# A change to a kernel

A Trainium2 kernel in raw Bass. Each change is traced through the code before it is run; then its result is given, and at the end why.

## The inputs

From the reference program:

~~~python
kernel_name = 'mk_gnn_preln_d4_gnn_r32_470e0b'
~~~

The reference program's inputs, by name, type and shape:

~~~text
x: float32 [3125, 128]
src: int32 [53125]
dst: int32 [53125]
edge_attr_2: float32 [53125, 2]
edge_weight: float32 [53125]
L0_gnn_mW1: float32 [258, 128]
L0_gnn_mb1: float32 [128]
L0_gnn_mW2: float32 [128, 128]
L0_gnn_mb2: float32 [128]
L0_gnn_uW1: float32 [256, 128]
L0_gnn_ub1: float32 [128]
L0_gnn_uW2: float32 [128, 128]
L0_gnn_ub2: float32 [128]
L0_gnn_gamma: float32 [128]
L0_gnn_beta: float32 [128]
L1_gnn_W1: float32 [128, 128]
L1_gnn_b1: float32 [128]
L1_gnn_W2: float32 [128, 128]
L1_gnn_b2: float32 [128]
L2_gnn_W: float32 [128, 128]
L2_gnn_bias: float32 [128]
~~~

## The kernel

This version passes the check below. Parts that the changes do not touch are left out, as marked.

~~~python
import concourse.bass as bass
from concourse import mybir
from contextlib import ExitStack
def gnn_kernel(nc, x_in, src_in, dst_in, ea_in, ew_in, mW1, mb1, mW2, mb2, uW1, ub1, uW2, ub2,
               gamma, beta, W1, b1, W2, b2, W3, b3, out):
    fp32, bf16 = mybir.dt.float32, mybir.dt.bfloat16
    i32, u32, u8 = mybir.dt.int32, mybir.dt.uint32, mybir.dt.uint8
    fp32r = mybir.dt.float32r
    ALU = mybir.AluOpType
    ACT = mybir.ActivationFunctionType
    AX = mybir.AxisListType
    N, D = x_in.shape
# ... lines 13 to 15 left out
    NT = -(-N // 128)
    NP = NT * 128
# ... lines 18 to 20 left out
    PARTS = 3
# ... lines 22 to 32 left out
    GROUPS = 7
    NBLK = GROUPS * 128
    STEPS = NP // 32
    CB = 8
    NW = CB // 2
    KCOLS = 4 * NT
# ... lines 39 to 41 left out
    assert KBASE + KCOLS < 0 and NBLK >= 8 * STEPS
    LAG = 4
    assert STEPS + LAG == NQ
    PIECES = [[t, t + 1] for t in range(0, NT - 3, 2)] + [list(range(NT - 3, NT))]
    NPC = len(PIECES)
    IN_SWEEP = NPC - 1
    PW = 256
# ... lines 49 to 63 left out
    win_tab = nc.dram_tensor("edge_windows", [ROWS16, 256], i32).ap()
    dst_row = nc.dram_tensor("dst_row", [NQ, QE], bf16).ap()
    ea_rows = nc.dram_tensor("ea_rows", [2, NQ * QE], fp32).ap()
    cnt_tab = nc.dram_tensor("count_blocks", [STEPS, 128, 32 * NT], u8).ap()
    w_tab = nc.dram_tensor("weight_blocks", [STEPS, 128, 32 * NT], fp32).ap()
    deg_tab = nc.dram_tensor("degrees", [4, 4 * NBLK], fp32).ap()
# ... lines 70 to 72 left out
    with ctx:
        def sb(name, shape, dt=fp32):
            return ctx.enter_context(nc.sbuf_tensor(name, shape, dt))
        def sem(name):
            return ctx.enter_context(nc.semaphore(name))
# ... lines 78 to 92 left out
        sd = sb("sd", [128, NT])
        rs = sb("rs", [128, NT])
        nb = sb("nb", [128, NT])
        rs2 = sb("rs2", [128, NT])
        nb2 = sb("nb2", [128, NT])
        rs3 = sb("rs3", [128, NT])
        nb3 = sb("nb3", [128, NT])
        rest = sb("rest", [128, 2, 4 * D])
        cnt_p = rest[0:1, :, :].rearrange("p k e -> p (k e)")
        g3 = sb("g3", [128, NT, D])
        deg = sb("deg", [128, 2, NT])
        deg_r = sb("deg_r", [NT, 2, 128])
        dv = sb("dv", [128, 6, NT])
        DINV2, DINV3, D09, SELF3, T0_, T1_ = range(6)
        ident = sb("ident", [128, 128])
        iota = sb("iota", [128, 128])
        pio = sb("pio", [128, 1])
        pio_i = sb("pio_i", [128, 1], i32)
        eps = sb("eps", [128, 1])
        iota_k = sb("iota_k", [128, KCOLS, 2], bf16)
        iota_l = sb("iota_l", [128, 128, 2], bf16)
        thr = sb("thr", [128, GROUPS])
        zerob = sb("zerob", [128, 512], bf16)
        onesr = sb("onesr", [128, 128])
        ones = onesr[:, 0:1]
        w_m1 = sb("w_m1", [128, 2, D])
        w_m2 = sb("w_m2", [128, D])
        w_u1 = sb("w_u1", [128, 2, D])
        w_u2 = sb("w_u2", [128, D])
        w_11 = sb("w_11", [128, D])
        w_12 = sb("w_12", [128, D])
        w_3 = sb("w_3", [128, D])
        cols = sb("cols", [128, 2])
        npio = sb("npio", [128, 1])
        bc = sb("bc", [128, 6, D])
        B_U2, B_GA, B_BE, B_L1, B_L1B, B_L2 = range(6)
        idx = sb("idx", [128, NQ, 4], u32)
# ... lines 130 to 138 stand in the diff
        last16 = sb("last16", [128, 33])
        prev_i = sb("prev_i", [128, 2], i32)
        prev_f = sb("prev_f", [128, 1])
        c16 = sb("c16", [128, GROUPS])
        sidx = sb("sidx", [128, GROUPS], u32)
        whole = sb("whole", [128, 2])
        whole1 = sb("whole1", [1, 4])
        flag_i = sb("flag_i", [1, 1], i32)
        degw = sb("degw", [128, 4, GROUPS, 4])
        NWT = 17
        CON = 13
        RING = 3
        with nc.sbuf_tensor("wide_room", [128, RING * UC * 32 * NT // 2], fp32r) as wide_room:
            pass
        room = sb("room", [128, RING * UC * 32 * NT // 2])
        at = [0]
        def carve(words):
            at[0] += words
            assert at[0] <= RING * UC * 32 * NT // 2
            return room[:, at[0] - words:at[0]]
        GS, QS, TS, RS, OS, OUTS, SETS = 6, 6, 4, 3, 3, 4, 3
        LEAD = 4
        mov_w = carve(SETS * (1 + PARTS) * NW * KCOLS)
        sta_w = carve(SETS * NW * 128)
        wout_w = carve(OUTS * 32 * NT)
        carve(9600 - at[0])
        G = carve(GS * 4 * D).rearrange("p (k c d) -> p k c d", k=GS, c=4)
        Qr = carve(QS * D).rearrange("p (k d) -> p k d", k=QS)
        sT = carve(TS * QE).rearrange("p (k e) -> p k e", k=TS)
        row_bc = carve(TS * QE // 2).bitcast(bf16).rearrange("p (k e) -> p k e", k=TS)
        off_row = carve(QE).bitcast(bf16).rearrange("p (k e) -> p k e", k=2)
        cnt_w = carve(OUTS * 32 * NT // 4)
        carve(17920 - at[0])
        agg_flat = carve(2 * PW)
        inv_p = carve(3 * PW)
        g3_flat = g3[:, :, :].rearrange("p t d -> p (t d)")
        R = g3_flat[:, 0:RS * 4 * D].rearrange("p (k c d) -> p k c d", k=RS, c=4)
        oh = g3_flat[:, RS * 4 * D:RS * 4 * D + OS * QE].rearrange("p (k c n) -> p k c n", k=OS, c=4)
        agg = agg_flat.rearrange("p (k e) -> p k e", k=2)
        mov = mov_w.bitcast(bf16).rearrange("p (s a i c t) -> p s a i c t", s=SETS, a=1 + PARTS, i=NW, t=2)
        sta = sta_w.bitcast(bf16).rearrange("p (s i n t) -> p s i n t", s=SETS, i=NW, t=2)
# ... lines 180 to 189 left out
        dst_l = ST[0:NQ, 0:HALO].bitcast(i32)
        src_l = ST[0:NQ, HALO:2 * HALO].bitcast(i32)
# ... lines 192 to 194 left out
        early = room[:, 0:at[0]]
        dst_r = early[0:NQ, 0:QE]
        pw = early[0:NQ, QE:QE + 2 * HALO].rearrange("p (e f) -> p e f", f=2)
        pw_i = early[0:NQ, QE:QE + 2 * HALO].bitcast(i32)
        AT = QE + 2 * HALO
        ea_l = early[0:NQ, AT:AT + 2 * QE]
        ea_r = early[0:NQ, AT + 2 * QE:AT + 4 * QE].rearrange("p (i e) -> p i e", i=2)
        dst_b = early[0:NQ, AT + 4 * QE:AT + 4 * QE + QE // 2].bitcast(bf16)
        assert AT + 5 * QE <= 2 * NW * (KCOLS * (1 + PARTS) + 128) + 3 * 32 * NT
        Pst = G
        WE = GROUPS * 128
        win = pair[:, 0:2 * WE].rearrange("p (g e f) -> p g e f", g=GROUPS, f=2)
        win_i = pair[:, 0:2 * WE].bitcast(i32).rearrange("p (g e f) -> p g e f", g=GROUPS, f=2)
        def temp(n):
            return pair[:, (2 + n) * WE:(3 + n) * WE]
        def by_block(a):
            return a.rearrange("p (g e) -> p g e", g=GROUPS)
        Dd, T_a, T_b, T_c, T_d = (temp(n) for n in range(5))
        less = by_block(T_d)[:, :, 0:32]
        NCH = 4 * NQ
        wat = [0]
        def again(words):
            wat[0] += words
            return room[:, wat[0] - words:wat[0]]
        z_iota = again(NP)
        z_oh = again(NP)
        z_G = again(2 * D).rearrange("p (k d) -> p k d", k=2)
        z_R = again(D)
        z_dsti = again(NCH).bitcast(i32)
        z_dstf = again(NCH)
        z_w = again(NCH)
        z_ea = again(2 * NCH).rearrange("p (c i) -> p c i", i=2)
        z_ix = again(2).bitcast(u32)
        z_wc = again(2 * D).rearrange("p (i d) -> p i d", i=2)
        z_mb = again(D)
        z_st = again(2 * 4 * D).rearrange("p (k c) -> p k c", k=2)
        assert wat[0] <= RING * UC * 16 * NT
        ps = ctx.enter_context(nc.psum_tensor("ps", [128, 8 * 512], fp32))
        def bank(j, n=512):
# ... lines 234 to 239 stand in the diff
        def dense_bank(j):
            return j if j else 7
        def P_row(j):
            return (Pst[:, j, :, :] if j < GS else R[:, 0, :, :]).rearrange("p t d -> p (t d)")
        s_con = sem("constants_made_then_counts_widened_by_pool")
        s_pad = sem("padding_made")
        s_dst = sem("dst_loaded")
        s_src = sem("src_loaded")
        s_w = sem("weights_of_edges_loaded")
        s_ea = sem("ea_loaded")
        s_xc = [sem(f"x_loaded_{k}") for k in range(3)]
        s_wt = sem("weights_loaded")
        s_q125 = sem("window_tail_loaded")
        s_dve = sem("dve_chain")
        s_act = sem("act_chain")
        s_pool = sem("pool_chain")
        s_lst = sem("first_counts_loaded")
        s_prev = sem("dst_before_quad_loaded")
        s_of = sem("quad_of_block")
        s_lg = sem("last_dst_in_psum")
        s_pk = sem("edges_packed")
        s_pst = sem("edge_windows_stored")
        s_sidx = sem("windows_known")
        s_win = sem("windows_gathered")
        s_dr = sem("dst_in_window")
        s_drs = sem("dst_row_stored")
        s_eap = sem("ea_split")
        s_eas = sem("ea_rows_stored")
        s_srcf = sem("src_as_float")
        s_edT = sem("edges_transposed")
        s_edE = sem("edges_by_column")
        s_unp = sem("windows_unpacked")
        s_kmm = sem("keys_transposed")
        s_kev = sem("keys_read")
        s_wp = sem("weight_parts")
        s_whole = sem("edges_counted")
        s_fmm = sem("flag_summed")
        s_flag = sem("flag_known")
        s_zero = sem("sums_zeroed")
        s_deg = sem("degrees_by_block")
        s_dst4 = sem("degrees_stored")
        s_dld = sem("degrees_loaded")
        s_degT = sem("degrees_by_node")
        s_rb = sem("bias_of_sums")
        s_dv = sem("degree_factors")
        s_x0 = sem("h0_and_x_biased")
        LN = range(5)
        s_var = [sem(f"ln{n}_variance") for n in LN]
        s_root = [sem(f"ln{n}_root") for n in LN]
        s_norm = [sem(f"ln{n}_scale") for n in LN]
        s_rows = [sem(f"ln{n}_rows") for n in LN]
        STAGES = ["T0", "P", "Q", "A", "U", "V", "T1", "O1", "T2", "O2", "O3"]
        mm = {n: sem(f"{n}_done") for n in STAGES}
        ev = {n: sem(f"{n}_read") for n in STAGES}
        s_pt = sem("p_rows_stored")
        s_gat = [sem(f"gathered_{k}") for k in range(GS)]
        s_row = [sem(f"dst_spread_{k}") for k in range(TS // 2)]
        s_ear = [sem(f"ea_placed_{k}") for k in range(TS // 2)]
        s_sT = sem("window_rows_ready")
        s_off = sem("rows_off_ready")
        s_oh = sem("onehot_ready")
        s_Qmm = sem("q_window_in_psum")
        s_Qr = sem("q_window_ready")
        s_pre = sem("messages_in_psum")
        s_R = sem("messages_ready")
# ... lines 305 to 310 stand in the diff
        s_cst = [sem(f"counts_stored_{k}") for k in range(OUTS // 2)]
        s_wst = [sem(f"weights_stored_{k}") for k in range(OUTS // 2)]
        s_sc = sem("sums_scaled")
        s_hi = sem("parts_hi")
        s_wa = sem("counts_widened_by_act")
        s_wd = sem("counts_widened_by_dve")
        s_lo = sem("parts_lo")
        s_ld = [sem(f"piece_degrees_then_chunk_loaded_{k}") for k in range(RING)]
        s_den = {s: sem(f"dense_{s}") for s in (1, 2, 3)}
        s_acc = {s: sem(f"sums_read_{s}") for s in (1, 2, 3)}
        s_bias = sem("own_rows")
        s_fin = sem("out_rows")
        s_out = sem("out_stored")
        z_set = sem("again_constants")
        z_ld = sem("again_edges_loaded")
        z_qst = sem("again_q_stored")
        z_kst = sem("again_rows_stored")
        z_turn = sem("again_turns")
        z_ixs = sem("again_indices")
        z_gat = {s: sem(f"again_gathered_{s}") for s in (1, 2, 3, 4)}
        z_rdy = sem("again_rows_ready")
        z_mm = sem("again_summed")
        z_step = sem("again_message_steps")
        z_acc = sem("again_sums_read")
        z_deg = sem("again_degrees")
        block = ctx.enter_context(nc.Block())
        def pipeline(*stages):
            for step in range(NC + max(lag for lag, stage in stages)):
                for lag, stage in stages:
                    if 0 <= step - lag < NC:
                        stage(step - lag)
        def width(j):
            return 128 * len(TILES[j])
        def tiles_of(a, j):
            return a[:, TILES[j][0]:TILES[j][-1] + 1, :]
        def part_of(a, j):
            return a[:, 512 * j:512 * j + width(j)]
# ... lines 348 to 352 left out
        def tiles_at(ts):
            return slice(ts[0], ts[-1] + 1)
        def cols_at(ts):
            return slice(128 * ts[0], 128 * (ts[-1] + 1))
# ... lines 357 to 364 left out
        def stored_blocks():
            return 16 * (STEPS // OUTS)
        ORDER = {1: [0, 1, 2, 3, 5, 6, 7, 4] + list(range(8, GROUPS_1)), 3: list(range(GROUPS_1))}
        place = {s: {m: n for n, m in enumerate(ORDER[s])} for s in ORDER}
# ... lines 369 to 373 left out
        def widened(s, m):
            by = widener(s, m)
            of = [(1, n) for n in ORDER[1] if widener(1, n) == by] + [(3, n) for n in ORDER[3] if widener(3, n) == by]
            at = of.index((s, m)) + 1
            return WIDE_SEM[by], (CON if by == "POOL" else 0) + at
# ... lines 379 to 392 left out
        def chunk_steps(j):
            return UC * j, min(UC, STEPS - UC * j)
        LOADS = [(1, j, 0) for j in range(1, NC)]
        LOADS += [(2, j, half) for j in range(NC) for half in range(2)][:2 * NC - 1]
# ... lines 397 to 405 left out
        def load_degrees(eng, r):
            if r == 0:
                eng.wait_ge(s_dst4, 64)
            else:
                eng.dma_start(invb, deg_tab[2:3, 0:NP].to_broadcast([128, NP])).then_inc(s_dld, 16)
                eng.dma_start(aggT, deg_tab[3:4, 0:NP].to_broadcast([128, NP])).then_inc(s_dld, 16)
            for k in range(2):
                eng.dma_start(deg_r[:, k, :], deg_tab[k, 0:NP].rearrange("(t p) -> t p", p=128)).then_inc(s_dld, 16)
        def inv_of(g):
            at = PW * (g % 3) if g < IN_SWEEP else 0
            return inv_p[:, at:at + 128 * len(PIECES[g])]
        def cnt_of(g):
            at = PW * (g % 3) if g < IN_SWEEP else 0
            return cnt_p[:, at:at + 128 * len(PIECES[g])]
        @block.sync
        def _(sp):
# ... lines 422 to 456 left out
            def piece_degrees(g):
                n, k = 128 * len(PIECES[g]), g % 3
                at = cols_at(PIECES[g])
                if g >= 3:
                    sp.wait_ge(ev["A"], g - 2 if g < IN_SWEEP else IN_SWEEP)
                sp.dma_start(inv_of(g), deg_tab[2:3, at].to_broadcast([128, n])).then_inc(s_ld[k], 16)
                sp.dma_start(cnt_of(g), deg_tab[0:1, at]).then_inc(s_ld[k], 16)
# ... lines 464 to 472 left out
            for slot, v in ((B_U2, ub2), (B_GA, gamma), (B_BE, beta), (B_L1, b1), (B_L1B, b2), (B_L2, b3)):
                loads.append((bc[:, slot, :], v.rearrange("(a d) -> a d", a=1).to_broadcast([128, D])))
# ... lines 475 to 516 left out
            def load_weights(j, half):
                u0 = UC * j + UC // 2 * half
                c = min(UC // 2, STEPS - u0)
                n = 2 * j + half
# ... lines 521 to 530 left out
                sp.dma_start(ring_w[n % 3][:, 0:c, :, :].rearrange("p u h c -> p u (h c)"),
                             w_tab[u0:u0 + c, :, :].rearrange("u p c -> p u c")).then_inc(landed(2, j, half)[0], 16)
            sp.wait_ge(s_wmm, 2 * STEPS)
# ... lines 534 to 537 left out
            for n, (s, j, half) in enumerate(LOADS):
# ... lines 539 to 543 left out
                if s == 2:
                    load_weights(j, half)
# ... lines 546 to 556 left out
            def store_out(r):
                for j, tiles in enumerate(TILES):
# ... lines 559 to 571 left out
            with sp.Else():
# ... lines 573 to 576 left out
                for i in range(2):
                    sp.dma_start(z_wc[:, i, :], mW1[2 * D + i:2 * D + i + 1, :].to_broadcast([128, D])).then_inc(z_ld, 16)
                sp.dma_start(z_mb, mb1.rearrange("(a d) -> a d", a=1).to_broadcast([128, D])).then_inc(z_ld, 16)
# ... lines 580 to 611 left out
        def _(pool):
            links = [0]
            def link(ins):
                links[0] += 1
                ins.then_inc(s_pool, 1)
                pool.wait_ge(s_pool, links[0])
# ... lines 618 to 630 left out
            def normed_rows(j):
                pool.wait_ge(s_norm[0], j + 1)
                for t in TILES[j]:
                    last = pool.tensor_scalar(h[:, t, :], x[:, t, :], rs[:, t:t + 1], nb[:, t:t + 1], ALU.mult, ALU.add)
                last.then_inc(s_rows[0], 1)
            count_up(T_c, [[4, NBLK]]).then_inc(s_con, 1)
            for j in range(2):
                normed_rows(j)
            pool.wait_ge(s_w, 48)
            pool.tensor_copy(pw[:, :, 1], w_l).then_inc(s_pk, 1)
            for j in range(2, NC):
                normed_rows(j)
            count_up(npio[:, :], [[0, 1]], step=-1).then_inc(s_con, 1)
            count_up(iota_k[:, :, :], [[1, KCOLS], [0, 2]], base=KBASE).then_inc(s_con, 1)
            count_up(iota_l[:, :, :], [[1, 128], [0, 2]]).then_inc(s_con, 1)
            pool.memset(zerob[:, :], 0.0).then_inc(s_con, 1)
            pool.wait_ge(s_ea, 48)
            pool.tensor_copy(ea_r, ea_l.rearrange("p (e i) -> p i e", i=2)).then_inc(s_eap, 1)
            def rows_at(to, table, at):
                return pool.indirect_dma_start(to, None, table, bass.IndirectOffsetOnAxis(ap=at, axis=0))
            pool.wait_ge(s_edE, 1)
            pool.wait_ge(s_pt, 16 * NC)
            for q in range(NQ):
                if q >= GS:
                    pool.wait_ge(s_pre, q - GS + 1)
                for c in range(4):
                    rows_at(G[:, q % GS, c, :], P_tab, idx[:, q, c:c + 1]).then_inc(s_gat[q % GS], 16)
                if q == 2:
                    pool.wait_ge(s_pst, 32)
                    pool.wait_ge(s_sidx, 1)
                    for g in range(GROUPS):
                        rows_at(win_i[:, g, :, :].rearrange("p e f -> p (e f)"), win_tab, sidx[:, g:g + 1])\
                            .then_inc(s_win, 16)
            def widen_group(s, m):
                widen(pool, s, m, pool.tensor_copy).then_inc(s_con, 1)
            def lo_part(j):
                pool.wait_ge(s_hi, NPC + j + 1)
                pool.tensor_tensor(tiles_of(Hr[:, :, 1, :], j), tiles_of(g3, j), tiles_of(hi_read, j), ALU.subtract)\
                    .then_inc(s_lo, 1)
            pool.wait_ge(s_oh, NQ)
            pool.wait_ge(s_bop, STEPS)
            widen_group(1, 0)
            pool.wait_ge(s_pre, NQ)
            widen_group(1, 1)
            widen_group(1, 2)
            for k in range(OUTS // 2):
                pool.wait_ge(s_cst[k], stored_blocks())
            for m in (3, 5, 6, 7, 4):
                widen_group(1, m)
            for m in range(8, GROUPS_1):
                if widener(1, m) == "POOL":
                    widen_group(1, m)
            for j in range(4):
                lo_part(j)
            pool.wait_ge(s_den[1], GROUPS_1)
            widen_group(3, 0)
            pool.wait_ge(s_den[2], 2 * NC - 3)
            widen_group(3, 1)
            pool.wait_ge(s_den[2], 2 * NC - 2)
            widen_group(3, 2)
            widen_group(3, 3)
            lo_part(4)
            for m in range(4, GROUPS_1):
                if widener(3, m) == "POOL":
                    widen_group(3, m)
            pool.wait_ge(s_flag, 1)
            flag = pool.value_load(flag_i[0:1, 0:1], min_val=0, max_val=1)
            with pool.If(flag > 0):
                pool.sem_inc(z_set, 1)
            with pool.Else():
                pool.wait_ge(s_out, 16 * NC)
                count_up(z_iota, [[1, NP]]).then_inc(z_set, 1)
                pool.wait_ge(z_ld, 16 * NLOADS)
                flat_idx = idx[:, :, :].rearrange("p q c -> p (q c)")
                for s in (1, 2, 3, 4):
                    if s == 1:
                        pool.wait_ge(z_qst, 16 * NC)
                        pool.wait_ge(s_pt, 32 * NC)
                    else:
                        pool.wait_ge(z_kst, 16 * (s - 1))
                    with pool.Fori(0, NCH) as c:
# ... lines 712 to 720 left out
        def _(act):
            links = [0]
            def link(ins):
                links[0] += 1
                ins.then_inc(s_act, 1)
                act.wait_ge(s_act, links[0])
# ... lines 727 to 731 left out
            for n, (tile, array, arrived) in enumerate(edges_in):
# ... lines 733 to 743 left out
            def rows(n, r, to, func, source=None, parts=TILES):
                def stage(j):
                    act.wait_ge(s_norm[n], seen(n, r, j))
                    for k, t in enumerate(parts[j]):
# ... lines 748 to 803 left out
            def half_of(weighed, hh):
                cols_of = block_out(hh)[:, :, KCOLS * weighed:KCOLS * weighed + KCOLS]
                return cols_of.rearrange("p b (h w) -> p b h w", w=4), slice(16 * hh, 16 * hh + 16)
            def read_blocks(u, hh):
                act.wait_ge(s_wmm, 2 * u + hh + 1)
                if u >= OUTS and hh == 0:
                    act.wait_ge(s_cst[u // 2 % (OUTS // 2)], 16 * (u // OUTS))
                of, at16 = half_of(0, hh)
                act.activation(cnt_out[:, u % OUTS, :, at16].rearrange("p h (b w) -> p b h w", w=4), of, ACT.Copy)\
                    .then_inc(s_cev, 1)
                if u >= OUTS and hh == 0:
                    act.wait_ge(s_wst[u // 2 % (OUTS // 2)], 16 * (u // OUTS))
                of, at16 = half_of(1, hh)
                act.activation(w_out[:, u % OUTS, :, at16].rearrange("p h (b w) -> p b h w", w=4), of, ACT.Copy)\
                    .then_inc(s_wev, 1)
            def read_keys(n, to, b):
                act.wait_ge(s_kmm, n)
                act.activation(to[:, 0:512], bank(b), ACT.Copy)
                act.activation(to[:, 512:NBLK], bank(b + 1, NBLK - 512), ACT.Copy).then_inc(s_kev, 1)
# ... lines 823 to 860 left out
            for q in range(NQ):
# ... lines 862 to 865 left out
                if q == 1:
                    read_keys(1, Kt, 4)
                    read_keys(2, LOt, 6)
# ... lines 869 to 975 left out
        def _(dve):
            links = [0]
            def link(ins):
                links[0] += 1
                ins.then_inc(s_dve, 1)
                dve.wait_ge(s_dve, links[0])
# ... lines 982 to 986 left out
            def variance(n, r, source=None, parts=TILES):
                def stage(j):
                    for k, t in enumerate(parts[j]):
# ... lines 990 to 996 left out
            def norm(n, r, by=None, more=(), parts=TILES):
                def stage(j):
# ... lines 999 to 1001 left out
                    if by is not None:
                        link(dve.tensor_tensor(rs[:, ts], rs[:, ts], dv[:, by, ts], ALU.mult))
                    last = dve.scalar_tensor_tensor(nb[:, ts], mv[:, ts, 0], -1.0, rs[:, ts], ALU.mult, ALU.mult)
                    if more:
                        link(last)
                    for factor, scale, bias in more:
                        dve.tensor_tensor(scale[:, ts], rs[:, ts], dv[:, factor, ts], ALU.mult)
                        last = dve.tensor_tensor(bias[:, ts], nb[:, ts], dv[:, factor, ts], ALU.mult)
# ... lines 1010 to 1016 left out
            link(dve.scalar_tensor_tensor(sq[:, :], pio[:, :], 30.0, sq[:, :], ALU.mult, ALU.add))
# ... lines 1018 to 1028 left out
            dve.scalar_tensor_tensor(pw_i.rearrange("p (e f) -> p e f", f=2)[:, :, 0], dst_f, 4096.0, src_f,
                                     ALU.mult, ALU.add).then_inc(s_pk, 1)
# ... lines 1031 to 1042 left out
            dve.tensor_scalar(last16[0:NQ, 32:33], pio[0:NQ, :], 32.0, None, ALU.mult)
# ... lines 1044 to 1046 left out
            for n, (b, to) in enumerate(((2, idx), (1, dstT))):
# ... lines 1048 to 1055 left out
            dve.wait_ge(s_con, 8)
            dve.tensor_tensor(whole[0:NQ, 1:2], span[0:NQ, 2:3], span[0:NQ, 3:4], ALU.add)
            dve.wait_ge(s_pk, 2)
            dve.memset(ST[:, :], 0.0).then_inc(s_zero, 1)
            def windows_begin():
                dve.wait_ge(s_lg, 1)
                found = bank(0, 33 * GROUPS).rearrange("p (g e) -> p g e", e=33)
                link(dve.tensor_tensor(less, found[:, :, 0:32],
                                       thr[:, :].rearrange("p (g a) -> p g a", a=1).to_broadcast([128, GROUPS, 32]),
                                       ALU.is_lt))
                link(dve.tensor_reduce(c16[:, :], less, AX.X, ALU.add))
                link(dve.tensor_tensor(c16[:, :], c16[:, :], found[:, :, 32], ALU.add))
                link(dve.tensor_scalar(c16[:, :], c16[:, :], float(ROWS16 - 1), None, ALU.min))
                dve.tensor_copy(sidx[:, :], c16[:, :]).then_inc(s_sidx, 1)
            def add(q):
                if q in SLOT:
                    name, g = SLOT[q]
                    dve.wait_ge(mm[name], g + 1)
                elif q + LEAD < NQ:
                    dve.wait_ge(s_Qmm, q + LEAD + 1)
                else:
                    dve.wait_ge(s_seg, q + 1)
                if q == 0:
                    dve.wait_ge(s_zero, 1)
                else:
                    dve.wait_ge(s_add, q)
                at = first(q)
                dve.tensor_tensor(ST[:, at:at + 128], ST[:, at:at + 128], bank(2 + q % 2, 128), ALU.add)\
                    .then_inc(s_add, 1)
            def q_window(n):
                dve.wait_ge(s_Qmm, max(n + 1, LEAD))
                if n >= QS:
                    dve.wait_ge(s_pre, n - QS + 1)
                dve.tensor_copy(Qr[0:WIN, n % QS, :], q_bank(n)[0:WIN, :]).then_inc(s_Qr, 1)
            def onehot(q):
                if q >= OS:
                    dve.wait_ge(s_seg, q - OS + 1)
# ... lines 1093 to 1114 stand in the diff
                pk = win_i[:, :, :, 0]
                link(dve.tensor_single_scalar(by_block(T_a.bitcast(i32)), pk, 12, ALU.arith_shift_right))
                for g in range(GROUPS):
                    last = dve.tensor_scalar(by_block(Dd)[:, g, :], by_block(T_a.bitcast(i32))[:, g, :], thr[:, g:g + 1],
                                             None, ALU.subtract)
                link(last)
                dve.tensor_scalar(by_block(T_b.bitcast(i32)), pk, 7, 31, ALU.arith_shift_right, ALU.bitwise_and)
                link(dve.tensor_scalar(T_a, Dd, 4.0, None, ALU.is_lt))
                link(dve.scalar_tensor_tensor(T_a, Dd, 0.0, T_a, ALU.is_ge, ALU.mult))
                dve.tensor_reduce(whole[:, 0:1], T_a, AX.X, ALU.add).then_inc(s_whole, 1)
                dve.tensor_single_scalar(by_block(T_c.bitcast(i32)), pk, 127, ALU.bitwise_and)
                link(dve.scalar_tensor_tensor(T_b, T_b.bitcast(i32), 4.0, Dd, ALU.mult, ALU.add))
                dve.scalar_tensor_tensor(T_b, T_b, float(KBASE), T_a, ALU.add, ALU.mult).then_inc(s_unp, 1)
                dve.tensor_copy(T_c, T_c.bitcast(i32)).then_inc(s_unp, 1)
            def weight_parts():
                dve.wait_ge(s_kev, 3)
                dve.wait_ge(s_unp, 2)
                link(dve.tensor_copy(Wp[:, 0, :], T_d))
                link(dve.tensor_tensor(T_a, T_d, Wp[:, 0, :], ALU.subtract))
                link(dve.tensor_copy(Wp[:, 1, :], T_a))
                link(dve.tensor_tensor(T_a, T_a, Wp[:, 1, :], ALU.subtract))
                link(dve.tensor_copy(Wp[:, 2, :], T_a))
            def find_flag():
                dve.wait_ge(s_fmm, 1)
                link(dve.tensor_copy(whole1[:, 0:2], ps[0:1, 512 * 6:512 * 6 + 2]))
                dve.tensor_scalar(whole1[:, 2:3], whole1[:, 0:1], float(NQ * QE), None, ALU.is_equal)
                link(dve.tensor_scalar(whole1[:, 3:4], whole1[:, 1:2], 0.0, None, ALU.is_equal))
                dve.tensor_tensor(flag_i[:, :], whole1[:, 2:3], whole1[:, 3:4], ALU.mult).then_inc(s_flag, 1)
            def block_degrees(w):
                dve.wait_ge(s_kmm, 3)
                link(dve.tensor_scalar(T_b, Dd, float(w), None, ALU.is_equal))
                dve.tensor_reduce(degw[:, 0, :, w], by_block(T_b), AX.X, ALU.add)
                link(dve.tensor_tensor(by_block(T_c), by_block(T_b), win[:, :, :, 1], ALU.mult))
                last = dve.tensor_reduce(degw[:, 1, :, w], by_block(T_c), AX.X, ALU.add)
                link(last)
            def block_factors():
                dve.tensor_scalar(degw[:, 3, :, :], degw[:, 0, :, :], 1.0, None, ALU.min).then_inc(s_deg, 1)
                dve.tensor_scalar(degw[:, 2, :, :], degw[:, 0, :, :], 1.0, None, ALU.max).then_inc(s_deg, 1)
                dve.wait_ge(s_deg, 2)
                dve.reciprocal(degw[:, 2, :, :], degw[:, 2, :, :]).then_inc(s_deg, 2)
            def bias_of(slot, n):
                return bc[:, slot:slot + 1, :].to_broadcast([128, n, D])
# ... lines 1157 to 1166 left out
            def read_A_piece(g, of):
# ... lines 1168 to 1171 left out
                dve.tensor_tensor(agg_of(g), of, inv_of(g), ALU.mult).then_inc(ev["A"], 1)
# ... lines 1173 to 1175 left out
            def residual_piece(g):
                ts = tiles_at(PIECES[g])
                dve.wait_ge(s_rows[1], g + 1)
                link(dve.tensor_tensor(h[:, ts, :], h[:, ts, :], bias_of(B_GA, len(PIECES[g])), ALU.mult))
                link(dve.tensor_tensor(x[:, ts, :], x[:, ts, :], h[:, ts, :], ALU.add))
                variance(2, 0, x, PIECES)(g)
            def lo_piece(g):
                ts = tiles_at(PIECES[g])
                dve.wait_ge(s_hi, g + 1)
                dve.tensor_tensor(Hr[:, ts, 1, :], h[:, ts, :], hi_read[:, ts, :], ALU.subtract).then_inc(s_lo, 1)
            def widen_group(s, m):
                widen(dve, s, m, dve.tensor_copy).then_inc(s_wd, 1)
            def widen_chunk(s, j):
                for m in range(NG * j, min(NG * (j + 1), GROUPS_1)):
                    if widener(s, m) == "DVE":
                        widen_group(s, m)
            steps = ((2, variance_V), (3, norm(1, 0, parts=PIECES)), (4, residual_piece),
                     (5, norm(2, 0, parts=PIECES)), (7, lo_piece))
            def piece_steps(q):
                for late, stage in steps:
                    name, g = SLOT.get(q - late, (None, None))
                    if name == "V":
                        stage(g)
            for n in range(LEAD):
                q_window(n)
            for q in range(NQ + 1):
                if q >= 1:
                    add(q - 1)
                    if q - 1 + LEAD < NQ:
                        q_window(q - 1 + LEAD)
                    if SLOT.get(q - 1, " ")[0] == "A":
                        read_A_piece(SLOT[q - 1][1], slot_bank(q - 1))
                if q == NQ:
                    break
                if q + 1 < NQ:
                    onehot(q + 1)
                if q == 1:
                    unpack()
# ... lines 1214 to 1219 stand in the diff
                    block_factors()
                if q == 46:
                    bias_h0(0)
                if q == 50:
                    bias_x(B_BE)
                    link(dve.tensor_tensor(bc[:, B_L1, :], bc[:, B_L1, :], bc[:, B_L1B, :], ALU.add))
                if 0 <= q + 2 - LAG < STEPS:
                    block_operands(q + 2 - LAG)
                piece_steps(q)
            def factors_begin(r):
                dve.wait_ge(s_degT, r + 1)
                link(dve.tensor_copy(deg[:, :, :], bank(3 if r == 0 else 7, 2 * NT).rearrange("p (k t) -> p k t", k=2)))
                dve.tensor_scalar(dv[:, T1_, :], deg[:, 0, :], 1.0, None, ALU.add)
                link(dve.tensor_scalar(dv[:, SELF3, :], deg[:, 1, :], 1.0, None, ALU.add))
                dve.tensor_scalar(dv[:, DINV2, :], dv[:, SELF3, :], 0.0, None, ALU.is_gt)
                dve.tensor_scalar(dv[:, T0_, :], dv[:, SELF3, :], TINY, None, ALU.max).then_inc(s_dv, 1)
            def factors_end(r):
                dve.wait_ge(s_dv, 3 * r + 2)
                dve.reciprocal(dv[:, T0_, :], dv[:, T0_, :])
                link(dve.reciprocal(dv[:, DINV3, :], dv[:, T1_, :]))
                dve.tensor_tensor(dv[:, DINV2, :], dv[:, DINV2, :], dv[:, T0_, :], ALU.mult)
                link(dve.tensor_scalar(dv[:, D09, :], dv[:, DINV3, :], 0.9, None, ALU.mult))
                link(dve.tensor_tensor(dv[:, SELF3, :], dv[:, D09, :], dv[:, DINV3, :], ALU.mult))
                dve.tensor_scalar(dv[:, SELF3, :], dv[:, SELF3, :], 0.1, None, ALU.add).then_inc(s_dv, 1)
                dve.wait_ge(s_dv, 3 * r + 3)
            def scale_sums(j):
                dve.wait_ge(z_acc, NC + j + 1)
                dve.tensor_tensor(part_of(ST, j), part_of(ST, j), part_of(invb, j), ALU.mult).then_inc(s_sc, 1)
            def read_A(j):
                dve.wait_ge(mm["A"], seen("A", 1, j))
                if j == 0:
                    dve.wait_ge(s_rb, 1)
                dve.tensor_tensor(part_of(aggT, j), part_of(aggT, j), bank(j, width(j)), ALU.add).then_inc(ev["A"], 1)
            def variance1(j):
                dve.wait_ge(mm["V"], seen("V", 1, j))
                variance(1, 1)(j)
            def residual(j):
                n = len(TILES[j])
                dve.wait_ge(s_rows[1], seen(1, 1, j))
                link(dve.tensor_tensor(tiles_of(h, j), tiles_of(h, j), bias_of(B_GA, n), ALU.mult))
# ... lines 1260 to 1312 left out
            def add_O2(r):
                def stage(j):
                    dve.wait_ge(mm["O2"], r * NC + j + 1)
                    for k, t in enumerate(TILES[j]):
                        last = dve.scalar_tensor_tensor(x[:, t, :], bank(j)[:, 128 * k:128 * k + 128],
                                                        dv[:, DINV2, t:t + 1], x[:, t, :], ALU.mult, ALU.add)
# ... lines 1319 to 1333 left out
            def finish(r, j):
                late_part(r, j)
                dve.wait_ge(mm["O3"], r * NC + j + 1)
                for k, t in enumerate(TILES[j]):
                    last = dve.scalar_tensor_tensor(own[:, t, :], bank(j)[:, 128 * k:128 * k + 128],
                                                    dv[:, D09, t:t + 1], own[:, t, :], ALU.mult, ALU.add)
# ... lines 1340 to 1361 left out
            with dve.Else():
# ... lines 1363 to 1374 left out
                def onehot_all(s, c):
                    dve.wait_ge(z_mm, c + (s * NCH + 1))
                    dve.tensor_scalar(z_oh, z_iota, z_dstf[:, bass.ds(c, 1)], None, ALU.is_equal)
# ... lines 1378 to 1384 left out
                with dve.Fori(0, NCH) as c:
                    onehot_all(1, c)
                    dve.wait_ge(z_gat[1], c * 32 + 32)
                    dve.scalar_tensor_tensor(z_R, z_wc[:, 0, :], z_ea[:, bass.ds(c, 1), 0], z_G[:, 0, :],
                                             ALU.mult, ALU.add).then_inc(z_step, 1)
                    dve.wait_ge(z_step, c * 4 + 1)
                    dve.scalar_tensor_tensor(z_R, z_wc[:, 1, :], z_ea[:, bass.ds(c, 1), 1], z_R, ALU.mult, ALU.add).then_inc(z_step, 1)
# ... lines 1392 to 1405 left out
                with dve.Fori(0, NCH) as c:
                    onehot_all(3, c)
                    dve.wait_ge(z_gat[3], c * 16 + 16)
                    dve.tensor_scalar(z_R, z_G[:, 0, :], z_w[:, bass.ds(c, 1)], None, ALU.mult).then_inc(z_rdy, 1)
# ... lines 1410 to 1416 left out
        def _(pe):
            def transposes(to, source, tiles):
                for n, t in enumerate(tiles):
# ... lines 1420 to 1440 left out
            def node_rows(stage_name, r, weights):
                def stage(j):
# ... lines 1443 to 1445 left out
                    for k, t in enumerate(TILES[j]):
# ... lines 1447 to 1453 left out
            for j in range(NC):
                make_T0(0)(j)
                if j:
                    make_P(j - 1)
                if j == NC - 2:
                    edges(2, src_f, s_srcf)
                    edges(1, dst_r, s_dr)
            make_P(NC - 1)
            last_dst()
            def q_window(n):
                at = first(n)
                pe.matmul(q_bank(n), hT[:, at:at + 128], w_m1[:, 1, :], start=True, stop=True).then_inc(s_Qmm, 1)
            def pre(n):
                if n == 0:
                    pe.wait_ge(s_q125, 32 * QS + 16)
                pe.wait_ge(s_gat[n % GS], 64 * (n // GS + 1))
                pe.wait_ge(s_ear[n // 2 % (TS // 2)], 16 * (n // TS + 1))
                pe.wait_ge(s_sT, n + 1)
                pe.wait_ge(s_Qr, n + 1)
                if n >= 2:
                    pe.wait_ge(s_R, n - 1)
                for c in range(4):
                    to = bank(n % 2)[:, 128 * c:128 * c + 128]
                    pe.matmul(to, ident[:, :], G[:, n % GS, c, :], start=True, stop=False)
                    last = pe.matmul(to, sT[:, n % TS, 128 * c:128 * c + 128], Qr[:, n % QS, :], start=False, stop=True)
                last.then_inc(s_pre, 1)
            def seg(n):
                pe.wait_ge(s_R, n + 1)
                pe.wait_ge(s_oh, n + 1)
                if n >= 2:
                    pe.wait_ge(s_add, n - 1)
                pe.wait_ge(s_Qr, min(max(n - 1, 0) + LEAD, NQ))
                if n - 2 in SLOT:
                    name, g = SLOT[n - 2]
                    pe.wait_ge(ev[name], g + 1)
                for c in range(4):
                    last = pe.matmul(bank(2 + n % 2, 128), R[:, n % RS, c, :], oh[:, n % OS, c, :],
                                     start=c == 0, stop=c == 3)
                last.then_inc(s_seg, 1)
            def blocks(u, hh):
                if hh == 0:
                    pe.wait_ge(s_bop, u + 1)
                    if u == 0:
                        pe.wait_ge(s_kev, 3)
                        pe.wait_ge(s_flag, 1)
                if u >= 1:
                    pe.wait_ge(s_cev, 2 * u + hh - 1)
                    pe.wait_ge(s_wev, 2 * u + hh - 1)
                k = u % SETS
                for b in range(NW):
                    i, t = (NW * hh + b) // 2, b % 2
                    lo, to = sta[:, k, i, :, t], block_out(hh)[:, b, 0:2 * KCOLS]
                    pe.matmul(to.rearrange("p (a c) -> p a c", a=2), lo, mov[:, k, 0:2, i, :, t], start=True, stop=False)
                    for a in range(1, PARTS):
                        weighed = pe.matmul(to[:, KCOLS:2 * KCOLS], lo, mov[:, k, 1 + a, i, :, t],
                                            start=False, stop=a == PARTS - 1)
                weighed.then_inc(s_wmm, 1)
            def keys(n, of, b):
                for g in range(GROUPS):
                    last = pe.transpose(ps[:, 512 * b + 128 * g:512 * b + 128 * g + 128], of(g), ident[:, :])
                last.then_inc(s_kmm, 1)
            def piece_A(g, to):
                ts = PIECES[g]
                pe.wait_ge(s_add, complete(ts[-1]) + 1)
                pe.wait_ge(s_ld[g % RING], 32 * (g // 3 + 1))
                pe.matmul(to, w_m2[:, :], ST[:, cols_at(ts)], start=True, stop=False)
                pe.matmul(to, mb2r[:, :], cnt_of(g), start=False, stop=True).then_inc(mm["A"], 1)
            def piece_U(g, to):
                at = cols_at(PIECES[g])
                pe.wait_ge(ev["A"], g + 1)
                pe.matmul(to, w_u1[:, 0, :], hT[:, at], start=True, stop=False)
                pe.matmul(to, w_u1[:, 1, :], agg_of(g), start=False, stop=True).then_inc(mm["U"], 1)
            def piece_V(g, to):
                pe.wait_ge(ev["U"], g + 1)
                pe.wait_ge(s_x0, 1)
                for k, t in enumerate(PIECES[g]):
                    pe.matmul(to[:, 128 * k:128 * k + 128], ST[:, 128 * t:128 * t + 128], w_u2[:, :], start=True, stop=False)
                    last = pe.matmul(to[:, 128 * k:128 * k + 128], ident[:, :], h[:, t, :], start=False, stop=True)
                last.then_inc(mm["V"], 1)
            piece = {"A": piece_A, "U": piece_U, "V": piece_V}
            pe.wait_ge(s_edE, 2)
            for n in range(LEAD):
# ... lines 1536 to 1572 left out
            def make_V(j):
                pe.wait_ge(ev["U"], seen("U", 1, j))
                pe.wait_ge(s_x0, 2)
                for k, t in enumerate(TILES[j]):
# ... lines 1577 to 1600 left out
            def by_node(stage_name, j, *products):
                for k, t in enumerate(TILES[j]):
                    for n, (lhsT, weights) in enumerate(products):
# ... lines 1604 to 1606 left out
            def dense_group(s, m):
# ... lines 1608 to 1610 left out
                at = wide[place[s][m] % 4]
                pe.wait_ge(*widened(s, m))
                for k in range(GT):
# ... lines 1614 to 1616 left out
                    for a in range(2):
                        last = pe.matmul(to, Hr[:, t, a, :], at[:, k, 0:n],
# ... lines 1619 to 1623 left out
            def dense2(j):
                for half in range(2 if j < NC - 1 else 1):
                    c = min(UC // 2, STEPS - UC * j - UC // 2 * half)
                    pe.wait_ge(*landed(2, j, half))
                    for t in range(NT):
                        if j == 0 and half == 0 and t % 4 == 0:
                            pe.wait_ge(s_rows[3], t // 4 + 1)
                        last = pe.matmul(bank(dense_bank(j))[:, 256 * half:256 * half + 32 * c], h[:, t, :],
                                         ring_w[(2 * j + half) % 3][:, 0:c, t, :], start=t == 0, stop=t == NT - 1)
# ... lines 1633 to 1653 left out
            pe.wait_ge(s_cev, 2 * STEPS)
            pe.wait_ge(s_wev, 2 * STEPS)
# ... lines 1656 to 1747 left out
~~~

## The check

Each version is built for the chip and then run in the instruction-level simulator with its race detector on. The run must end, and the outputs must be finite and agree with the reference within bounds. A version can fail by a data race, a semaphore race, a deadlock, NaN or inf, wrong values, a read of memory that it has not written, or a refusal by the build. The simulator fills memory that was never written with NaN and refuses most reads of bytes that still belong to an earlier tile.

## Change 1, to the kernel above

~~~diff
--- before.py
+++ after.py
@@ -130,9 +130,8 @@
         with nc.sbuf_tensor("wide_a", [128, GT, 512], fp32r) as wide_a:
             pass
         dstT = sb("dstT", [128, NQ, 4])
-        Kt = sb("Kt", [128, NBLK], bf16)
-        LOt = sb("LOt", [128, NBLK], bf16)
-        Wp = sb("Wp", [128, PARTS, NBLK], bf16)
+        by_step = sb("by_step", [128, 2 + PARTS, NBLK], bf16)
+        Kt, LOt, Wp = by_step[:, 0, :], by_step[:, 1, :], by_step[:, 2:2 + PARTS, :]
         span = sb("span", [128, 8])
         q8_i = sb("q8_i", [128, 1], i32)
         sq = sb("sq", [128, 1])
@@ -234,6 +233,9 @@
             return ps[:, 512 * j:512 * j + n]
         def block_out(hh):
             return ps[:, 1024 * (2 + hh):1024 * (3 + hh)].rearrange("p (b c) -> p b c", b=NW)
+        def step_values(u):
+            words = (2 + PARTS) * CB // 2
+            return block_out(u % 2)[:, NW - 1, 2 * KCOLS:2 * KCOLS + words]
         def q_bank(n):
             at = 256 if 2 <= n < LEAD else 128
             return bank(2 + n % 2)[:, at:at + 128]
@@ -305,6 +307,7 @@
         s_seg = sem("quad_in_psum")
         s_add = sem("quad_added")
         s_bop = sem("block_operands")
+        s_val = sem("values_of_step_copied")
         s_cev = sem("counts_read")
         s_wmm = sem("weights_in_psum")
         s_wev = sem("weights_read")
@@ -1093,22 +1096,28 @@
                 for c in range(4):
                     last = dve.tensor_scalar(oh[:, q % OS, c, :], iota[:, :], dstT[:, q, c:c + 1], None, ALU.is_equal)
                 last.then_inc(s_oh, 1)
-            def blocks_of(a, u, n):
-                return a[:, CB * u:CB * u + CB].rearrange("p (i a t) -> p i a t", a=1, t=2)\
+            def copy_values(u):
+                dve.tensor_single_scalar(step_values(u).bitcast(i32).rearrange("p (k b) -> p k b", b=CB // 2),
+                                         by_step[:, :, CB * u:CB * u + CB].bitcast(i32), 0, ALU.bitwise_or).then_inc(s_val, 1)
+            def blocks_of(k, u, n):
+                return step_values(u).bitcast(bf16)[:, CB * k:CB * k + CB].rearrange("p (i a t) -> p i a t", a=1, t=2)\
                     .to_broadcast([128, NW, n, 2])
             def block_operands(u):
                 if u >= SETS:
                     dve.wait_ge(s_wmm, 2 * (u - SETS + 1))
                 k = u % SETS
+                dve.wait_ge(s_val, u + 1)
                 link(dve.tensor_tensor(mov[:, k, 0, :, :, :],
                                        iota_k[:, :, :].rearrange("p (a c) t -> p a c t", a=1)
-                                       .to_broadcast([128, NW, KCOLS, 2]), blocks_of(Kt, u, KCOLS), ALU.is_equal))
+                                       .to_broadcast([128, NW, KCOLS, 2]), blocks_of(0, u, KCOLS), ALU.is_equal))
+                if u + 1 < STEPS:
+                    copy_values(u + 1)
                 dve.tensor_tensor(sta[:, k, :, :, :],
                                   iota_l[:, :, :].rearrange("p (a c) t -> p a c t", a=1)
-                                  .to_broadcast([128, NW, 128, 2]), blocks_of(LOt, u, 128), ALU.is_equal)
+                                  .to_broadcast([128, NW, 128, 2]), blocks_of(1, u, 128), ALU.is_equal)
                 for a in range(PARTS):
                     last = dve.tensor_tensor(mov[:, k, 1 + a, :, :, :], mov[:, k, 0, :, :, :],
-                                             blocks_of(Wp[:, a, :], u, KCOLS), ALU.mult)
+                                             blocks_of(2 + a, u, KCOLS), ALU.mult)
                 last.then_inc(s_bop, 1)
             def unpack():
                 dve.wait_ge(s_win, 16 * GROUPS)
@@ -1214,6 +1223,7 @@
                 if q == 2:
                     weight_parts()
                     find_flag()
+                    copy_values(0)
                 if 8 <= q < 40 and q % 8 == 0:
                     block_degrees(q // 8 - 1)
                 if q == 40:
~~~

### Trace

1. Hunks in diff order.
 - Kt, LOt and Wp become views of one SBUF tile, `by_step` [128, 5, 896] bf16.
 - `step_values(u)` names 20 fp32 words of PSUM inside `block_out(u % 2)`, b = 3, from column 2*KCOLS.
 - New semaphore `s_val`.
 - `copy_values(u)` is a VectorE copy from `by_step` into those PSUM words. `blocks_of` now reads them as bf16, `block_operands` waits on `s_val`, and copies for u + 1.
 - `copy_values(0)` is added at q == 2.

2. Sizes. GROUPS = 7 with 4 nodes per block (`deg_tab` is 4 * NBLK wide) suggests NT in 25..28. `PIECES` splits cleanly for odd NT, and `carve(9600 - at[0])` bounds 3*4*4*4NT + 1536 + 128NT by 9600, so NT = 25 (9536 words) and NT = 27 does not fit. Then KCOLS = 100, STEPS = 100, NQ = 104. The words are 200..219 of a 256-column row, so they fit. The matmuls write `to = block_out(hh)[:, b, 0:2 * KCOLS]`, columns 0..199. No byte overlaps.

3. Banks. `block_out(0)` is ps columns 2048..3071, banks 4 and 5; `block_out(1)` is 3072..4095, banks 6 and 7. Row b = 3 of hh = 0 starts at 2816, so even steps use 3016..3035, in bank 5. Odd steps use 4040..4059, in bank 7. `blocks(u, hh)` writes b = 2, 3 into these same two banks, on all partitions.

4. Is the aliasing of Kt, LOt, Wp sound? ACT writes `to[:, 0:512]` and `to[:, 512:NBLK]` of planes 0 and 1; `weight_parts` writes `Wp[:, 0..2, :]`, planes 2..4. The same 5 * 896 elements are allocated as before. `weight_parts` waits `s_kev` 3 and each of its writes ends in a link, and `copy_values(0)` comes after it. All five planes are written first; this closes.

5. Are the operands legal? The copy has an i32 output, 4 bytes, so the Trainium skill's PSUM page allows the write; in-plane starts are 8u bf16, 16-byte multiples, and 8 bf16 become 4 i32, matching the [5, 4] view. OR with 0 keeps bits. The later reads take bf16 from PSUM, which the same page allows at element alignment, with one PSUM tensor input per instruction: the other is `iota_k`, `iota_l` or `mov` in SBUF. Plane k sits at bf16 offset 8k, as `CB * k` reads. Legal.

6. Is `s_val` counted right? `copy_values(0)` gives 1 at q = 2, before `block_operands(0)` in that iteration, which waits 1. `block_operands(u)` issues copy u + 1, and u + 1 waits u + 2. At u = 99 none is issued. Only VectorE increments it, and each copy is waited before the next is issued. No deadlock or ambiguous count.

7. Can copy u + 1 destroy step u's values? It goes to the other parity. It replaces step u - 1's values, whose last readers, three multiplies, are earlier on the same queue, with the link after the first compare of step u between. The values survive.

8. Does the first copy meet earlier users of bank 5? ACT's `read_keys(1, Kt, 4)` reads banks 4 and 5, and `s_kev` 3 was waited. `find_flag` reads bank 6 on VectorE itself. The visible start is clean.

9. Now the steady trips: are VectorE's accesses to banks 5 and 7 ordered with TensorE's? VectorE, for step u, has `dve.wait_ge(s_wmm, 2 * (u - SETS + 1))` when u >= 3: for u = 3 it is 2, step 0 done; for u = 50 it is 96, steps up to 47 done; for u = 99 it is 194, steps up to 96 done. Steps 48 and 49 may thus be in flight while step 50 is made. TensorE, in `blocks(49, hh)`, waits `s_bop` 50, meaning step 49's operands exist, and `s_cev`/`s_wev`, which are ACT counts. It waits on nothing that belongs to step 50.

10. Do other waits close this gap? `block_operands(50)` runs at q = 52, after `add(51)`, which follows TensorE's seg(51) or a later window or slot on that queue. `STEPS + LAG == NQ` suggests blocks(u) sits around TensorE trip u + 4, but the loop is left out. On that placement blocks(47) may be known finished, while blocks(48) belongs to trip 52. seg(52) waits `s_oh` 53, `s_add` 51 and `s_Qr` 55: onehot(52), add(50) and q_window(54), all in VectorE iteration 51 before `block_operands(49)`. Nothing there waits for iteration 52's operands. So blocks(48) and `block_operands(50)` can overlap.

11. The collision by banks: during VectorE's step 50 the compares and multiplies read bank 5, and copy 51 writes bank 7. blocks(48, 0) writes bank 5 and blocks(48, 1) writes bank 7. The start is the same: steps 1 and 2 have no `s_wmm` wait at all, while blocks(0) may start at `s_bop` 1. Copy 2 writes bank 5 beside blocks(0, 0).

12. Would disjoint columns excuse it? No. The Trainium skill's PSUM page says two engines on one bank and quadrant at once raise a collision even with disjoint columns, and asks for guarding by bank and quadrant. The printed code obeys this elsewhere: seg waits `s_Qr` for windows in columns 128..255 though it writes columns 0..127 of that bank.

13. ACT is a second party. `read_blocks(u, hh)` reads every b of `block_out(hh)`, banks 5 and 7 included, waiting only `s_wmm` and store semaphores. VectorE waits neither `s_cev` nor `s_wev` before touching the bank, and ACT shows no wait on `s_val` or `s_bop` there. That pair is unordered too, reads against reads included.

14. Ranking. Bytes, dtypes, counts and the values themselves hold, so build refusal, deadlock and wrong values are not indicated. The fault is that small words were placed in banks that TensorE keeps writing and ACT keeps reading, without a bank-level wait in either direction. It recurs over about 100 steps, so an overlap is very likely. The left-out TensorE loop could hold an extra wait, but no printed semaphore of VectorE would carry the needed order, apart from a later `s_bop` count. The forecast is a PSUM bank conflict, reported as a data race.

Verdict before the run: it fails with a data race (chance of passing: 8 in 100).

### Result

The version failed with a data race.

~~~text
PsumBankConflict: PSUM bank conflict (core 0): PE WRITE(ps) and the earlier DVE READ(ps) both use PSUM bank 7, partitions 0-31, and nothing orders them: the earlier instruction is DVE instruction #161 and engine PE is only synchronized with DVE instructions through #160.
Prior Instruction I-5351 : DVE TensorTensor wait:S[values_of_step_copied]>=2 out=[dt.bfloat16@room_set+3200:[[38400, 128], [1, 800]]] in=[dt.bfloat16@iota_k_set:[[200, 128], [0, 4], [1, 200]], dt.bfloat16@ps_set+8080:[[8192, 128], [2, 4], [0, 100], [1, 2]]] op=AluOpType.is_equal  update:S[dve_chain]++1
Current Instruction I-9408 :  PE Matmult out=[dt.float32@ps_set+3584:[[4096, 128], [1, 200]]] in=[dt.bfloat16@room_set+600:[[38400, 128], [800, 2], [2, 100]], dt.bfloat16@room_set+10368:[[38400, 128], [2, 128]]] start_tensor_calc=True stop_tensor_calc=False tile_size=(128, 128) tile_position=(0, 0) 
~~~

## Why change 1 failed

Another version passed the same check. Against the failing version (the hunks that bear on the fault; 4 others are left out):

~~~diff
--- before.py
+++ after.py
@@ -233,9 +234,6 @@
             return ps[:, 512 * j:512 * j + n]
         def block_out(hh):
             return ps[:, 1024 * (2 + hh):1024 * (3 + hh)].rearrange("p (b c) -> p b c", b=NW)
-        def step_values(u):
-            words = (2 + PARTS) * CB // 2
-            return block_out(u % 2)[:, NW - 1, 2 * KCOLS:2 * KCOLS + words]
         def q_bank(n):
             at = 256 if 2 <= n < LEAD else 128
             return bank(2 + n % 2)[:, at:at + 128]
@@ -1096,29 +1094,29 @@
                 for c in range(4):
                     last = dve.tensor_scalar(oh[:, q % OS, c, :], iota[:, :], dstT[:, q, c:c + 1], None, ALU.is_equal)
                 last.then_inc(s_oh, 1)
-            def copy_values(u):
-                dve.tensor_single_scalar(step_values(u).bitcast(i32).rearrange("p (k b) -> p k b", b=CB // 2),
-                                         by_step[:, :, CB * u:CB * u + CB].bitcast(i32), 0, ALU.bitwise_or).then_inc(s_val, 1)
-            def blocks_of(k, u, n):
-                return step_values(u).bitcast(bf16)[:, CB * k:CB * k + CB].rearrange("p (i a t) -> p i a t", a=1, t=2)\
-                    .to_broadcast([128, NW, n, 2])
             def block_operands(u):
                 if u >= SETS:
                     dve.wait_ge(s_wmm, 2 * (u - SETS + 1))
-                k = u % SETS
-                dve.wait_ge(s_val, u + 1)
-                link(dve.tensor_tensor(mov[:, k, 0, :, :, :],
-                                       iota_k[:, :, :].rearrange("p (a c) t -> p a c t", a=1)
-                                       .to_broadcast([128, NW, KCOLS, 2]), blocks_of(0, u, KCOLS), ALU.is_equal))
-                if u + 1 < STEPS:
-                    copy_values(u + 1)
-                dve.tensor_tensor(sta[:, k, :, :, :],
-                                  iota_l[:, :, :].rearrange("p (a c) t -> p a c t", a=1)
-                                  .to_broadcast([128, NW, 128, 2]), blocks_of(1, u, 128), ALU.is_equal)
-                for a in range(PARTS):
-                    last = dve.tensor_tensor(mov[:, k, 1 + a, :, :, :], mov[:, k, 0, :, :, :],
-                                             blocks_of(2 + a, u, KCOLS), ALU.mult)
-                last.then_inc(s_bop, 1)
+                k, h2 = u % SETS, NW // 2
+                halves = [slice(h2 * half, h2 * half + h2) for half in range(2)]
+                def blocks_half(a, n, at):
+                    return a[:, CB * u + 2 * at.start:CB * u + 2 * at.stop].rearrange("p (i a t) -> p i a t", a=1, t=2)\
+                        .to_broadcast([128, h2, n, 2])
+                for at in halves:
+                    dve.tensor_tensor(mov[:, k, 0, at, :, :],
+                                      iota_k[:, :, :].rearrange("p (a c) t -> p a c t", a=1)
+                                      .to_broadcast([128, h2, KCOLS, 2]), blocks_half(Kt, KCOLS, at), ALU.is_equal)\
+                        .then_inc(s_mask, 1)
+                for at in halves:
+                    dve.tensor_tensor(sta[:, k, at, :, :],
+                                      iota_l[:, :, :].rearrange("p (a c) t -> p a c t", a=1)
+                                      .to_broadcast([128, h2, 128, 2]), blocks_half(LOt, 128, at), ALU.is_equal)
+                for half, at in enumerate(halves):
+                    dve.wait_ge(s_mask, 2 * u + half + 1)
+                    for a in range(PARTS):
+                        last = dve.tensor_tensor(mov[:, k, 1 + a, at, :, :], mov[:, k, 0, at, :, :],
+                                                 blocks_half(Wp[:, a, :], KCOLS, at), ALU.mult)
+                    last.then_inc(s_bop, 1)
             def unpack():
                 dve.wait_ge(s_win, 16 * GROUPS)
                 pk = win_i[:, :, :, 0]
@@ -1223,7 +1221,6 @@
                 if q == 2:
                     weight_parts()
                     find_flag()
-                    copy_values(0)
                 if 8 <= q < 40 and q % 8 == 0:
                     block_degrees(q // 8 - 1)
                 if q == 40:
~~~

The message's pair decodes from the code. DVE reads `ps_set+8080` in bf16, which is fp32 column 4040. That is `step_values(1)`, row b = 3 of `block_out(1)`, in bank 7. The wait `values_of_step_copied>=2` makes it the first compare of `block_operands(1)`. PE writes column 3584 with moving offset 600 in slot 0, which is i = 3, so it is `blocks(0, 1)` with b = 2, also bank 7.

`blocks(0, ...)` waits `pe.wait_ge(s_bop, u + 1)`, that is 1, met by step 0's last multiply. That wait orders PE after step 0, not after step 1's compare. On DVE `add(2)`, `q_window(6)` and `onehot(4)` come between the two; the message puts the compare at #161 and PE's knowledge of DVE at #160. In the other direction `if u >= SETS` gives step 1 no `s_wmm` wait.

The columns are disjoint, so no byte clashes. The rule that decides is the skill's PSUM page: two engines on one bank and 32-partition quadrant collide whatever the columns, and accesses must be guarded by bank and quadrant.

The repair drops `step_values` and `copy_values` and reads `Kt`, `LOt` and `Wp` from SBUF through `blocks_half`. DVE's operand building then no longer touches these banks, which is a cure. On a chip an overlap would do harm: that page reports status 1004 and wrong read data (this kernel: not run).

The trace in hindsight. The forecast was right. One clause of step 14 is false: besides a later `s_bop` count, later counts of `s_oh`, `s_add` or `s_Qr`, which VectorE increments on the same queue, would also order TensorE after a step's reads; the verdict does not rest on that clause. Steps 9, 11 and 12 decided it: step 11 named the start, "Steps 1 and 2 have no `s_wmm` wait at all", which is where the checker stopped, though its example was copy 2 in bank 5 and the reported pair is step 1's compare in bank 7. The message confirms KCOLS = 100 and column 4040 from steps 2 and 3. Step 10's placement of `blocks(48)` in trip 52 rests on the left-out TensorE loop and was not tested. Step 13's ACT pair follows from printed waits but is not run; the passing version lacks it, since its operand building leaves those banks.

To carry over. When a change parks small values in spare columns of a PSUM bank, check every other engine's accesses to that bank and quadrant, not to those columns. A wait that orders the operands of one step does not order the next step's reads of the bank.
